# A change to a kernel

A Trainium2 kernel in raw Bass. Each change is traced through the code before it is run; then its result is given, and at the end why.

## The inputs

From the reference program:

~~~python
kernel_name = 'mk_vit_tower_d1_tok_img1024_r4_acc035'
~~~

The reference program's inputs, by name, type and shape:

~~~text
x: float32 [64, 3, 96, 96]
L0_tok_W1: float32 [768, 256]
L0_tok_b1: float32 [256]
L0_tok_W2: float32 [256, 256]
L0_tok_b2: float32 [256]
L0_attn_q_w: float32 [256, 256]
L0_attn_q_b: float32 [256]
L0_attn_k_w: float32 [256, 256]
L0_attn_k_b: float32 [256]
L0_attn_v_w: float32 [256, 256]
L0_attn_v_b: float32 [256]
L0_attn_o_w: float32 [256, 256]
L0_attn_o_b: float32 [256]
L0_ffn_task_ids: int32 [4]
L0_ffn_gw1: float32 [256, 512]
L0_ffn_gb1: float32 [512]
L0_ffn_gw2: float32 [512, 8]
L0_ffn_gb2: float32 [8]
L0_ffn_We1: float32 [8, 256, 512]
L0_ffn_be1: float32 [8, 512]
L0_ffn_We2: float32 [8, 512, 256]
L0_ffn_be2: float32 [8, 256]
L0_ffn_Ws1: float32 [256, 512]
L0_ffn_bs1: float32 [512]
L0_ffn_Ws2: float32 [512, 256]
L0_ffn_bs2: float32 [256]
~~~

## The kernel

This version passes the check below. Parts that the changes do not touch are left out, as marked.

~~~python
import concourse.bass as bass
from concourse import mybir
from contextlib import ExitStack
F32 = mybir.dt.float32
BF16 = mybir.dt.bfloat16
I32 = mybir.dt.int32
U32 = mybir.dt.uint32
ALU = mybir.AluOpType
ACT = mybir.ActivationFunctionType
AX = mybir.AxisListType
ds = bass.ds
P = 128
IMAGES, SEQ = 64, 36
D = 256
CD = D // P
KP = 768 // P
H, DH = 16, 16
HC = H // CD
HID = 512
CH = HID // P
E = 8
T = IMAGES * SEQ
NG = 3 * SEQ
GROUPS = -(-IMAGES // 3)
NL = T - (GROUPS - 1) * NG
ROW = D + 1 + E
REGION = T + P
DUMMY = E * REGION
TILES = 2 * T // P + E - 1
EPS = 1e-5
QUART = 4
C_ID = 0
C_MASK = C_ID + P
C_HEAD = C_MASK + NG
C_TRI = C_HEAD + HC
C_IOTA = C_TRI + P
C_BASE = C_IOTA + E
C_LT = C_BASE + E
C_J = C_LT + E * E
C_TOK = C_J + TILES * E
C_PADT = C_TOK + GROUPS
C_VALID = C_PADT + 1
C_N = C_VALID + 1
CHOOSE = 5
ROUTE = 16
PAIRS = GROUPS // 2
SENDS = 4
BLOCK = 32
VSTEP = DH + BLOCK
class Group:
    def __init__(self, turns, turn, r, count):
        self.turns, self.turn, self.r = turns, turn, r
        self.g = turn * turns + r
        self.par = r % 2
        known = isinstance(self.g, int)
        self.exists = not known or 0 <= self.g < count
        self.n = NL if known and self.g == GROUPS - 1 else NG
        self.n2 = NG + NL if known and self.g == PAIRS - 1 else 2 * NG
    def group(self, i):
        return Group(2, self.g, i, GROUPS)
    def is_number(self, g):
        return isinstance(self.g, int) and self.g == g
    def use(self, slots):
        return self.turn * (self.turns // slots) + self.r // slots + 1
def wait(engine, semaphore, value):
    if isinstance(value, int) and value <= 0:
        return
    engine.wait_ge(semaphore, value)
def wait_alone(engine, semaphore, value):
    if isinstance(value, int) and value <= 0:
        return
    engine.wait_ge(semaphore, value)
    if not isinstance(value, int):
        engine.nop(nofuse=True)
def pipeline(engine, step, depth, count=GROUPS, turns=2):
    start = -(-(depth + 2) // turns) * turns
    stop = (count - 1) // turns * turns
    def run(turn, u):
        step(lambda s: Group(turns, turn + (u - s) // turns, (u - s) % turns, count))
    for t in range(start):
        run(t // turns, t % turns)
    with engine.Fori(start // turns, stop // turns) as turn:
        for u in range(turns):
            run(turn, u)
    for t in range(stop, count + depth):
        run(t // turns, t % turns)
def head_at(i):
    c, s, b = i // HC, i // QUART % 2, i % QUART
    return c * HC + 2 * b + s
def spread(ap, shape):
    return ap.unsqueeze(1).broadcast_to(shape)
def spread_in(ap, shape):
    return ap.unsqueeze(2).broadcast_to(shape)
def vit_kernel(nc, a):
    ctx = ExitStack()
    with ctx:
        def sb(name, shape, dt=F32):
            return ctx.enter_context(nc.sbuf_tensor(name, shape, dt))
        def sem(name):
            return ctx.enter_context(nc.semaphore(name))
# ... lines 101 to 109 left out
        wv = wattn[:, CD * 2 * D:CD * 3 * D].rearrange("p (k n) -> p k n", k=CD)
# ... lines 111 to 144 left out
        def pair(*shape):
            return [piece(*shape), piece(*shape)]
# ... lines 147 to 150 left out
        q_t = pair(CD, NG)
# ... lines 152 to 160 left out
        xn_t = sb("xn_t", [P, CD, NG])
        k_t = sb("k_t", [P, CD, NG])
# ... lines 163 to 165 left out
        rsum_t = sb("rsum_t", [P, CD, NG])
# ... lines 167 to 182 left out
        before = [batch(E) for i in range(2)]
# ... lines 184 to 204 left out
        def late(*shape):
            n = shape[0] * (shape[1] if len(shape) > 1 else 1)
            v = routed[:, left[0]:left[0] + n]
            left[0] += n
            assert left[0] <= GROUPS * ROW
            return v if len(shape) == 1 else v.rearrange("p (c n) -> p c n", c=shape[0])
# ... lines 211 to 219 left out
        bank = [ctx.enter_context(nc.psum_tensor(f"bank{i}", [P, 512], F32)) for i in range(8)]
        def view(b, c, n):
            return bank[b][:, 0:c * NG].rearrange("p (c n) -> p c n", n=NG)[:, :, 0:n]
        S = {name: sem(name) for name in """
# ... lines 224 to 237 left out
        def _(sp):
            def load(dst, src, s, n=16):
                sp.dma_start(dst, src).then_inc(S[s], 16)
            load(w1, a["w1"], "w1_in")
            def load_patch(i):
                wait(sp, S["emb_done"], i * CD)
                src = a["patch"][ds(i * P, P), :]
                sp.dma_start(patch, src.rearrange("p (k n) -> p k n", k=KP)).then_inc(S["patch_in"], 16)
            load_patch(0)
            load(cols[:], a["cols"], "cols_in")
            load(const[:], a["const"], "const_in")
            load(w2, a["w2"], "w2_in")
            load(rows[:], a["rows"].broadcast_to([P, 4 * D]), "rows_in")
            load(wqk, a["wqk"], "wqk_in")
            load(wv, a["wv"], "wv_in")
            load(wo, a["wo"], "wo_in")
            load_patch(1)
            with sp.Fori(2, PAIRS) as i:
                load_patch(i)
            load(gw1[:], a["gw1"], "gw1_in")
            load(gw2[:], a["gw2"], "gw2_in")
            load(ws1[:], a["ws1"], "ws1_in")
            load(ws2[:], a["ws2"], "ws2_in")
            load(we1[:], a["we1"], "we1_in")
            sp.wait_ge(S["pv_done"], GROUPS)
            sp.wait_ge(S["rt_done"], GROUPS)
            load(we2, a["we2"], "late_in")
            sp.wait_ge(S["pad_set"], 1)
            sp.dma_start(a["slots"][DUMMY:DUMMY + P, :], pad[:]).then_inc(S["pads_in"], 16)
            sp.dma_start(a["acc"][T:T + P, :], pad[:, 0:D]).then_inc(S["acc_in"], 16)
            sp.wait_ge(S["tabled"], 1)
            for e in range(E):
                c = sp.value_load(count_i[0:1, e:e + 1], min_val=0, max_val=T)
                sp.dma_start(a["slots"][ds(c + e * REGION, P), :], pad[:]).then_inc(S["pads_in"], 16)
            sp.wait_ge(S["tabled"], 1)
            sp.wait_ge(S["sent_ready"], 1)
            load(be1r, a["be1"].broadcast_to([P, E * HID]), "late_in")
            load(be2r, a["be2"].broadcast_to([P, E * D]), "late_in")
            sp.wait_ge(S["pads_in"], 16 * (E + 1))
            for i in range(SENDS):
                sp.wait_ge(S[f"scatter{i}"], 16 * 2 * len(range(i, GROUPS, SENDS)))
            def tile_load(j, u):
                r = sp.value_load(table[0:1, ds(j, 1)], min_val=0, max_val=DUMMY)
                wait(sp, S["xet_done"], j - 3)
                wait(sp, S["meta_done"], j - 3)
                sp.dma_start(xe[u], a["slots"][ds(r, P), :]).then_inc(S[f"xe{u}_in"], 16)
            for j in range(4):
                tile_load(j, j)
            with sp.Fori(1, TILES // 4) as q:
                for u in range(4):
                    tile_load(q * 4 + u, u)
            for j in range(TILES // 4 * 4, TILES):
                tile_load(j, j % 4)
            sp.wait_ge(S["added"], 16 * TILES)
        @block.tensor
        def _(pe):
            mm = nc.tensor.matmul
            def embed(i, m, ks=range(KP)):
                pe.wait_ge(S["patch_in"], 16 * (i + 1))
                for k in ks:
                    last = mm(bank[3 - m][:, 0:2 * NG], w1[:, k, m * P:(m + 1) * P], patch[:, k, :],
                              start=k == 0, stop=k == KP - 1)
                if k == KP - 1:
                    last.then_inc(S["emb_done"], 1)
            def embed_ahead(G, ks):
                if G.exists and (not isinstance(G.turn, int) or G.turn + 1 < PAIRS):
                    wait(pe, S["probt_ready"], G.g * 4)
                    embed(G.turn + 1, G.r, ks)
            def token(G):
                n = G.n
                if G.is_number(0):
                    pe.wait_ge(S["w2_in"], 16)
                    pe.wait_ge(S["prep_dve"], 1)
                pe.wait_ge(S["silu_done"], G.turn + 1)
                wait(pe, S["v_ready"], G.g)
                for c in range(CD):
                    last = mm(bank[5][0:n, 0:D], silu[:, c, G.r * NG:G.r * NG + n], w2[:, c, :], start=c == 0, stop=c == CD - 1)
                last.then_inc(S["tok_done"], 1)
            def norm1_t(G):
                n = G.n
                if G.is_number(0):
                    pe.wait_ge(S["const_in"], 16)
                pe.wait_ge(S["ln1_done"], G.g + 1)
                wait(pe, S["rt_ready"], G.g - 1)
                for c in range(CD):
                    last = nc.tensor.transpose(bank[4][:, c * NG:c * NG + n], xn[0:n, c * P:(c + 1) * P],
                                               ident[0:n, 0:n])
                last.then_inc(S["t1_done"], 1)
            def project_qk(b, first, n):
                for c in range(CD):
                    m = first + c
                    for k in range(CD):
                        last = mm(bank[b][:, c * NG:c * NG + n], wqk[:, k, m * P:(m + 1) * P], xn_t[:, k, 0:n],
                                  start=k == 0, stop=k == CD - 1)
                last.then_inc(S["qk_done"], 1)
            def qkv(new, mid):
                G = new
                n = G.n
                if G.is_number(0):
                    for s in "wqk_in wv_in".split():
                        pe.wait_ge(S[s], 16)
                pe.wait_ge(S["xnt_ready"], G.g + 1)
                wait(pe, S["k_ready"], G.g)
                wait(pe, S["xn2t_ready"], G.g - 1)
                project_qk(6, CD, n)
                if mid.exists:
                    sums_t(mid)
                for k in range(CD):
                    last = mm(bank[5][0:n, 0:D], xn_t[:, k, 0:n], wv[:, k, :], start=k == 0, stop=k == CD - 1)
                last.then_inc(S["v_done"], 1)
                wait(pe, S["probt_ready"], G.g * 4)
                project_qk(0, 0, n)
            def scores(G):
                n = G.n
                pe.wait_ge(S["q_ready"], G.g + 1)
                for j in range(H // QUART):
                    pe.wait_ge(S["km_ready"], G.g * CD + j * QUART // HC + 1)
                    if j == 2:
                        pe.wait_ge(S["pre_done"], min(G.g + 3, CD * PAIRS) if isinstance(G.g, int) else G.g + 3)
                    wait(pe, S["probt_ready"], (G.g - 1) * 4 + j + 1)
                    o = view(j, QUART, n)[0:n]
                    c = j * QUART // HC
                    mm(o, q_t[G.par][:, c, 0:n], km[G.par][:, j * QUART:(j + 1) * QUART, 0:n], start=True,
                       stop=True).then_inc(S["score_done"], 1)
            def probs_t(G, j):
                n = G.n
                pe.wait_ge(S["exp_done"], G.g * 4 + j + 1)
                for i in range(QUART):
                    last = nc.tensor.transpose(bank[j][0:n, i * NG:i * NG + n], prob[0:n, j * QUART + i, 0:n],
                                               ident[0:n, 0:n])
                last.then_inc(S["pt_done"], 1)
            def values(G, j):
                n = G.n
                pe.wait_ge(S["v_ready"], G.g + 1)
                wait(pe, S["attt_ready"], G.g)
                c = j * QUART // HC
                pe.wait_ge(S["probt_ready"], G.g * 4 + j + 1)
                for b in range(QUART):
                    h, second = head_at(j * QUART + b), j % 2
                    at = DH + h * VSTEP - DH * second
                    last = mm(bank[7][b * BLOCK:(b + 1) * BLOCK, c * NG:c * NG + n],
                              v_wide[G.par][0:n, at:at + BLOCK], prob_t[0:n, j * QUART + b, 0:n],
                              start=not second, stop=bool(second))
                if j == H // QUART - 1:
                    last.then_inc(S["pv_done"], 1)
            def sums_t(G):
                n = G.n
                pe.wait_ge(S["rsum_done"], G.g * 3 + 3)
                nxt = min(G.g + 2, GROUPS) if isinstance(G.g, int) else G.g + 2
                pe.wait_ge(S["xnt_ready"], nxt)
                for c in range(CD):
                    last = nc.tensor.transpose(bank[4][:, (CD + c) * NG:(CD + c) * NG + n],
                                               rsum_w[0:n, c * HC:(c + 1) * HC, :].rearrange("p h d -> p (h d)"),
                                               ident[0:n, 0:n])
                last.then_inc(S["rt_done"], 1)
            def project(G):
                n = G.n
                if G.is_number(0):
                    pe.wait_ge(S["wo_in"], 16)
                pe.wait_ge(S["attt_ready"], G.g + 1)
                nxt = min(G.g + 2, GROUPS) if isinstance(G.g, int) else G.g + 2
                pe.wait_ge(S["k_ready"], nxt)
                wait(pe, S["xn2t_ready"], G.g)
                for c in range(CD):
                    last = mm(bank[6][0:n, 0:D], att_t[:, c, 0:n], wo[:, c, :], start=c == 0, stop=c == CD - 1)
                last.then_inc(S["o_done"], 1)
            def norm2_t(G):
                n = G.n
                pe.wait_ge(S["ln2_done"], G.g + 1)
                for c in range(CD):
                    last = nc.tensor.transpose(bank[6][:, c * NG:c * NG + n], xn2[0:n, c * P:(c + 1) * P],
                                               ident[0:n, 0:n])
                last.then_inc(S["t3_done"], 1)
            def hidden(G, w):
                n = G.n2
                for m in range(CH):
                    at = m % 2 * 2 * NG
                    for k in range(CD):
                        last = mm(bank[2 * G.par + m // 2][:, at:at + n], w[:, k, m * P:(m + 1) * P],
                                  xn2t_all[:, k, ds(G.g * 2 * NG, n)], start=k == 0, stop=k == CD - 1)
                return last
            def route_hidden(G):
                wait(pe, S["gelu_done"], G.g - 1)
                hidden(G, gw1).then_inc(S["gh_done"], 1)
            def start_b(i):
                pe.wait_ge(S["gw1_in"], 16)
                pe.wait_ge(S["xn2t_ready"], 2 * (i + 1))
                pe.wait_ge(S["probt_ready"], 4 * GROUPS)
                route_hidden(Group(2, 0, i, PAIRS))
            def step_a(at):
                new, mid, old = at(0), at(1), at(2)
                if mid.exists:
                    scores(mid)
                if old.exists:
                    project(old)
                if old.is_number(GROUPS - 1):
                    start_b(1)
                if mid.exists:
                    probs_t(mid, 0)
                if new.exists:
                    token(new)
                if mid.exists:
                    probs_t(mid, 1)
                    values(mid, 0)
                    probs_t(mid, 2)
                    values(mid, 1)
                    probs_t(mid, 3)
                    values(mid, 2)
                    values(mid, 3)
                embed_ahead(new, range(0, 2))
                if new.exists:
                    norm1_t(new)
                if old.exists:
                    norm2_t(old)
                embed_ahead(new, range(2, 4))
                if new.exists:
                    qkv(new, mid)
                elif mid.exists:
                    sums_t(mid)
                    start_b(0)
                embed_ahead(new, range(4, KP))
            pe.wait_ge(S["w1_in"], 16)
            for m in range(CD):
                embed(0, m)
            pipeline(pe, step_a, 2)
            def route_logits(G):
                n = G.n2
                pe.wait_ge(S["gelu_done"], G.g + 1)
                wait(pe, S["logit_out"], G.g - 1)
                for c in range(CH):
                    last = mm(bank[4 + G.par][0:E, 0:n], gw2[:, c, :], gh[G.par][:, c, 0:n], start=c == 0,
                              stop=c == CH - 1)
                last.then_inc(S["logit_done"], 1)
# ... lines 471 to 487 left out
            pe.wait_ge(S["xn2t_ready"], GROUPS)
            pe.wait_ge(S["rt_ready"], GROUPS)
            pe.wait_ge(S["attt_ready"], GROUPS)
            pipeline(pe, step_b, 2, PAIRS)
            def rank():
# ... lines 493 to 495 left out
                mm(ranks, ones[0:NG, 0:NG], before[1][0:NG].rearrange("p g e -> p (g e)"), start=False,
                   stop=True).then_inc(S["rank_done"], 1)
                mm(bank[7][0:1, 0:E], ones[0:NG, 0:1], count_all[0:NG, :], start=True, stop=True).then_inc(
                    S["totals_done"], 1)
            def shared_hidden(G):
                wait(pe, S["shgelu_done"], G.g - 1)
                hidden(G, ws1).then_inc(S["sh_done"], 1)
# ... lines 503 to 513 left out
            def step_c(at):
                if at(0).exists:
                    shared_hidden(at(0))
                if at(0).is_number(1):
                    rank()
                if at(1).exists:
                    shared_out(at(1))
            pe.wait_ge(S["ws1_in"], 16)
            pe.wait_ge(S["ws2_in"], 16)
            pe.wait_ge(S["gelu_done"], PAIRS)
            pipeline(pe, step_c, 1, PAIRS)
            pe.wait_ge(S["tabled"], 1)
            pe.wait_ge(S["we1_in"], 16)
            pe.wait_ge(S["late_in"], 48)
            pe.wait_ge(S["shgelu_done"], PAIRS)
            pe.wait_ge(S["acc_ready"], PAIRS)
            def expert_of(G):
                return pe.value_load(table[0:1, ds(G.g + TILES, 1)], min_val=0, max_val=E - 1)
# ... lines 532 to 562 left out
            def step_d(at):
# ... lines 564 to 568 left out
                    down(at(3))
                if at(2).exists:
                    hidden_t(at(2))
            pipeline(pe, step_d, 3, TILES, 4)
        @block.scalar
        def _(act):
            def act_tanh(G):
                wait(act, S["silu_done"], G.turn)
                act.wait_ge(S["pre_done"], (G.turn + 1) * CD)
                nc.scalar.activation(tanh_h[:], pre[:], ACT.Tanh, scale=0.5).then_inc(S["tanh_done"], 1)
            def act_rt(G):
                act.wait_ge(S["rt_done"], G.g + 1)
                nc.scalar.copy(rsum_t[:, :, 0:G.n], view(4, 2 * CD, G.n)[:, CD:, :]).then_inc(S["rt_ready"], 1)
            def act_exp(G, j):
                n = G.n
                act.wait_ge(S["diff_done"], G.g * 4 + j + 1)
                pj = prob[0:n, j * QUART:(j + 1) * QUART, 0:n]
                nc.scalar.activation(pj, pj, ACT.Exp, scale=DH ** -0.5).then_inc(S["exp_done"], 1)
            def act_probt(G, j):
                n = G.n
                act.wait_ge(S["pt_done"], G.g * 4 + j + 1)
                wait(act, S["pv_done"], G.g)
                nc.scalar.copy(prob_t[0:n, j * QUART:(j + 1) * QUART, 0:n], view(j, QUART, n)[0:n]).then_inc(
                    S["probt_ready"], 1)
            def act_xnt(G):
                act.wait_ge(S["t1_done"], G.g + 1)
                nc.scalar.copy(xn_t[:, :, 0:G.n], view(4, CD, G.n)).then_inc(S["xnt_ready"], 1)
            def act_xn2t(G):
                act.wait_ge(S["t3_done"], G.g + 1)
                nc.scalar.copy(xn2t_all[:, :, ds(G.g * NG, G.n)], view(6, CD, G.n)).then_inc(S["xn2t_ready"], 1)
            def act_qk(G, i, dst, b):
                n = G.n
                act.wait_ge(S["qk_done"], G.g * 2 + i + 1)
                for c in range(CD):
                    m = (1 - i) * CD + c
                    last = nc.scalar.activation(dst[:, c, 0:n], bank[b][:, c * NG:c * NG + n], ACT.Identity,
                                                bias=qkbc[:, m:m + 1])
                last.then_inc(S["q_ready" if i else "k_ready"], 1)
            def step_a(at):
                new, mid, old = at(0), at(1), at(2)
                if new.exists and new.r == 0:
                    act_tanh(new)
                if mid.exists:
                    act_exp(mid, 0)
                    act_exp(mid, 1)
                    act_probt(mid, 0)
                    act_exp(mid, 2)
                    act_probt(mid, 1)
                    act_exp(mid, 3)
                    act_probt(mid, 2)
                    act_probt(mid, 3)
                if new.exists:
                    act_xnt(new)
                if old.exists:
                    act_xn2t(old)
                if new.exists:
                    wait(act, S["km_ready"], new.g * CD)
                    act_qk(new, 0, k_t, 6)
                if mid.exists:
                    act_rt(mid)
                if new.exists:
                    act_qk(new, 1, q_t[new.par], 0)
            act.wait_ge(S["cols_in"], 16)
            nc.scalar.activation(warm[:], cols[:, 0:1], ACT.Tanh)
            pipeline(act, step_a, 2)
            def act_gelu(G):
                act.wait_ge(S["gh_done"], G.g + 1)
                wait(act, S["logit_done"], G.g - 1)
                gelu(G, ACT.Gelu, gb1c).then_inc(S["gelu_done"], 1)
            def gelu(G, function, bias):
                n = G.n2
                for m in range(CH):
                    at = m % 2 * 2 * NG
                    last = nc.scalar.activation(gh[G.par][:, m, 0:n], bank[2 * G.par + m // 2][:, at:at + n],
                                                function, bias=bias[:, m:m + 1])
                return last
            def step_b(at):
                if at(0).exists:
                    act_gelu(at(0))
            pipeline(act, step_b, 2, PAIRS)
            act.wait_ge(S["choose"], CHOOSE * GROUPS)
            nc.scalar.activation(num[0:NG], num[0:NG], ACT.Tanh, scale=0.5).then_inc(S["htanh_done"], 1)
            def act_shared(G):
                act.wait_ge(S["sh_done"], G.g + 1)
                act.wait_ge(S["logit_done"], PAIRS)
                wait(act, S["so_done"], G.g - 1)
                gelu(G, ACT.Gelu_apprx_tanh, bs1c).then_inc(S["shgelu_done"], 1)
            def acc_store(G):
                act.wait_ge(S["acc_ready"], G.g + 1)
                if G.n2 == 2 * NG:
                    src = resid[0:NG, ds(G.g * 2 * D, 2 * D)].rearrange("p (i d) -> p i d", i=2)
# ... lines 660 to 666 left out
            def step_c(at):
                if at(0).exists:
                    act_shared(at(0))
                if at(2).exists:
                    acc_store(at(2))
            pipeline(act, step_c, 2, PAIRS)
            def act_rows(G):
                act.wait_ge(S["xet_done"], G.g + 1)
                nc.scalar.copy(xe_t[G.par][:, :, :], bank[G.par][:, 0:D].rearrange("p (c n) -> p c n", c=CD)).then_inc(
                    S["xet_ready"], 1)
            def act_egelu(G):
                act.wait_ge(S["epre_done"], G.g + 1)
                wait(act, S["eht_done"], G.g - 1)
                nc.scalar.activation(ehid[G.par][:, :], epre[:, :], ACT.Gelu_apprx_tanh).then_inc(S["egelu_done"], 1)
            def step_d(at):
                if at(0).exists:
                    act_rows(at(0))
                if at(1).exists:
                    act_egelu(at(1))
            pipeline(act, step_d, 3, TILES, 4)
        @block.vector
        def _(dve):
            V = nc.vector
            dve.wait_ge(S["const_in"], 16)
            dve.wait_ge(S["w2_in"], 16)
            V.tensor_scalar(w2, w2, 0.5, None, ALU.mult)
            V.memset(ones[:], 1.0).then_inc(S["prep_dve"], 1)
            def dve_pre(i, m, done):
                dve.wait_ge(S["emb_done"], done)
                wait(dve, S["silu_done"], i)
                V.tensor_scalar(pre[:, m, :], bank[3 - m][:, 0:2 * NG], b1c[:, m:m + 1], None,
                                ALU.add).then_inc(S["pre_done"], 1)
            def pre_ahead(G):
                if not isinstance(G.turn, int) or G.turn + 1 < PAIRS:
                    dve_pre(G.turn + 1, G.r, G.g + CD + 1)
            def dve_silu(G):
                dve.wait_ge(S["tanh_done"], G.turn + 1)
                wait(dve, S["tok_done"], G.g)
                V.scalar_tensor_tensor(out=silu[:], in0=tanh_h[:], scalar=1.0, in1=pre[:],
                                       op0=ALU.add, op1=ALU.mult).then_inc(S["silu_done"], 1)
            def largest(G, j):
                n = G.n
                pj = prob[0:n, j * QUART:(j + 1) * QUART, 0:n]
                dve.wait_ge(S["score_done"], G.g * 4 + j + 1)
                wait(dve, S["pt_done"], (G.g - 1) * 4 + j + 1)
                wait(dve, S["rsum_done"], (G.g - 1) * 3 + 1)
                mask = spread(const[0:n, C_MASK:C_MASK + n], [n, QUART, n])
                V.tensor_tensor(pj, view(j, QUART, n)[0:n], mask, ALU.add).then_inc(S["mask_done"], 1)
                dve.wait_ge(S["mask_done"], G.g * 4 + j + 1)
                wait(dve, S["diff_done"], (G.g - 1) * 4 + j + 1)
                V.reduce_max(smax[0:n, j * QUART:(j + 1) * QUART], pj, AX.X).then_inc(S["smax_done"], 1)
            def dve_token(G):
                n = G.n
                dve.wait_ge(S["tok_done"], G.g + 1)
                wait(dve, S["base_done"], G.g)
                V.tensor_tensor(tok[0:n, :], bank[5][0:n, 0:D], b2r[0:n, :], ALU.add).then_inc(S["ln1_stat"], 1)
                wait_alone(dve, S["ln1_stat"], G.g * 3 + 1)
                V.bn_stats(stat[0:n, 0, :], tok[0:n, :]).then_inc(S["ln1_stat"], 1)
                wait_alone(dve, S["ln1_stat"], G.g * 3 + 2)
                V.bn_aggr(mv[0:n, 0, :], stat[0:n, 0:1, :]).then_inc(S["ln1_stat"], 1)
            def dve_norm1(G):
                n = G.n
                dve.wait_ge(S["ln1_rstd"], G.g * 2 + 2)
                wait(dve, S["t1_done"], G.g)
                V.tensor_scalar(xn[0:n, :], tok[0:n, :], mv[0:n, 0, 0:1], rstd[0:n, 0, :], ALU.subtract,
                                ALU.mult).then_inc(S["ln1_done"], 1)
            def dve_residual(G):
                n = G.n
                r = resid[0:n, ds(G.g * D, D)]
                dve.wait_ge(S["o_done"], G.g + 1)
                dve.wait_ge(S["base_done"], G.g + 1)
                V.tensor_tensor(r, bank[6][0:n, 0:D], r, ALU.add).then_inc(S["x1_done"], 1)
                wait_alone(dve, S["x1_done"], G.g + 1)
                V.bn_stats(stat[0:n, 1, :], r).then_inc(S["ln2_stat"], 1)
                wait_alone(dve, S["ln2_stat"], G.g * 2 + 1)
                V.bn_aggr(mv[0:n, 1, :], stat[0:n, 1:2, :]).then_inc(S["ln2_stat"], 1)
            def dve_norm2(G):
                n = G.n
                dve.wait_ge(S["ln2_rstd"], G.g * 2 + 2)
                wait(dve, S["t3_done"], G.g)
                wait(dve, S["routed_ready"], G.g)
                V.tensor_scalar(xn2[0:n, :], resid[0:n, ds(G.g * D, D)], mv[0:n, 1, 0:1], rstd[0:n, 1, :],
                                ALU.subtract, ALU.mult).then_inc(S["ln2_done"], 1)
            def dve_sums(G):
                n = G.n
                r = S["rsum_done"]
                dve.wait_ge(S["exp_done"], G.g * 4 + 4)
                for c in range(CD):
                    last = V.reduce_sum(rsum[0:n, c * HC:(c + 1) * HC].rearrange("p (b s) -> p s b", s=2),
                                        prob[0:n, c * HC:(c + 1) * HC, 0:n].rearrange("p (s b) k -> p s b k", s=2),
                                        AX.X)
                last.then_inc(r, 1)
                dve.wait_ge(r, G.g * 3 + 1)
                V.reciprocal(rsum[0:n, :], rsum[0:n, :]).then_inc(r, 1)
                dve.wait_ge(r, G.g * 3 + 2)
                wait(dve, S["rt_done"], G.g)
                V.tensor_copy(rsum_w[0:n, :, :], spread_in(rsum[0:n, :], [n, H, DH])).then_inc(r, 1)
            def dve_attention(G):
                n = G.n
                dve.wait_ge(S["pv_done"], G.g + 1)
                dve.wait_ge(S["rt_ready"], G.g + 1)
                wait(dve, S["o_done"], G.g)
                V.tensor_tensor(att_t[:, :, 0:n], view(7, CD, n), rsum_t[:, :, 0:n], ALU.mult).then_inc(
                    S["attt_ready"], 1)
            def dve_values(G):
                n = G.n
                dve.wait_ge(S["v_done"], G.g + 1)
                dst = v_wide[G.par][0:n, DH:].rearrange("p (h d) -> p h d", d=VSTEP)[:, :, 0:DH]
                V.tensor_tensor(dst, bank[5][0:n, 0:D].rearrange("p (h d) -> p h d", d=DH),
                                vbr[0:n, :].rearrange("p (h d) -> p h d", d=DH), ALU.add).then_inc(S["v_ready"], 1)
            def step_a(at):
                new, mid, old = at(0), at(1), at(2)
                if mid.exists:
                    largest(mid, 0)
                    largest(mid, 1)
                if new.exists and new.r == 0:
                    dve_silu(new)
                if mid.exists:
                    largest(mid, 2)
                    largest(mid, 3)
                if old.exists:
                    dve_residual(old)
                if new.exists:
                    dve_token(new)
                if old.exists:
                    dve_norm2(old)
                if new.exists:
                    dve_norm1(new)
                if mid.exists:
                    dve_sums(mid)
                if mid.exists:
                    dve_attention(mid)
                if new.exists:
                    dve_values(new)
                    pre_ahead(new)
            dve.wait_ge(S["cols_in"], 16)
            dve.wait_ge(S["rows_in"], 16)
            dve.wait_ge(S["v_zeroed"], 1)
            for m in range(CD):
                dve_pre(0, m, CD)
            pipeline(dve, step_a, 2)
            def dve_logits(G):
                wait(dve, S["logitt_done"], G.g - 1)
                dve.wait_ge(S["logit_done"], G.g + 1)
                V.tensor_scalar(logit_t[G.par][:, 0:G.n2], bank[4 + G.par][0:E, 0:G.n2], gb2c, None,
                                ALU.add).then_inc(S["logit_out"], 1)
            def choose(pair, i):
                G = pair.group(i)
# ... lines 815 to 821 left out
                V.max_index(whose[0:n, :], order[0:n, :], logit[0:n, :]).then_inc(r, 1)
                V.tensor_scalar(of_group(num, E, G), logit[0:n, :], order[0:n, 0:1], None, ALU.subtract).then_inc(r, 1)
                dve.wait_ge(r, G.g * CHOOSE + 4)
                V.tensor_copy(of_group(topf, 2, G), whose[0:n, 0:2]).then_inc(r, 1)
            def of_group(x, width, G):
                return x[0:G.n].rearrange("p g e -> p (g e)")[:, ds(G.g * width, width)]
            def step_b(at):
                if at(1).exists:
                    dve_logits(at(1))
                if at(2).exists:
                    choose(at(2), 0)
                    choose(at(2), 1)
# ... lines 834 to 838 left out
            def dve_shared(pair):
# ... lines 840 to 845 left out
                for i in range(2):
                    G = pair.group(i)
# ... lines 848 to 852 left out
            def after(instruction):
                nth[0] += 1
                instruction.then_inc(rt, 1)
                dve.wait_ge(rt, nth[0])
# ... lines 857 to 893 left out
            def then(instruction):
                done[0] += 1
                instruction.then_inc(st, 1)
                dve.wait_ge(st, done[0])
            def by_expert(x):
                return spread(x, [1, TILES, E])
# ... lines 900 to 921 left out
            def table_sums():
                then(V.tensor_tensor(tb[3], tb[0], tb[2], ALU.mult))
                then(V.tensor_tensor(tb[4], tb[0], by_expert(const[0:1, C_IOTA:C_IOTA + E]), ALU.mult))
                then(V.reduce_sum(table_f[:, 0:TILES], tb[3], AX.X))
                then(V.reduce_sum(table_f[:, TILES:2 * TILES], tb[4], AX.X))
            def table_idle():
                then(V.reduce_sum(table_f[:, 2 * TILES:], tb[0], AX.X))
                then(V.tensor_scalar(table_f[:, 2 * TILES:], table_f[:, 2 * TILES:], -float(DUMMY), float(DUMMY),
                                     ALU.mult, ALU.add))
                then(V.tensor_tensor(table_f[:, 0:TILES], table_f[:, 0:TILES], table_f[:, 2 * TILES:], ALU.add))
                V.tensor_copy(table[:, :], table_f[:, 0:2 * TILES]).then_inc(S["tabled"], 1)
            def build(pair, i):
                G, slot = pair.group(i), 2 * pair.par + i
                n = G.n
                wait(dve, S[f"scatter{slot}"], (pair.use(2) - 1) * 32)
                V.tensor_copy(sent[slot][0:n, :], routed[0:n, ds(G.g * ROW, ROW)])
                V.tensor_copy(slot_now[slot][0:n, :], slot_f[0:n, ds(G.g * 2, 2)]).then_inc(S["sent_ready"], 1)
# ... lines 939 to 948 left out
            def expert_of(G):
                return dve.value_load(table[0:1, ds(G.g + TILES, 1)], min_val=0, max_val=E - 1)
# ... lines 951 to 960 left out
            def dve_eht(G):
                dve.wait_ge(S["eht_done"], G.g + 1)
                V.tensor_copy(ehid_t[G.par][:, :, :],
                              bank[4 + G.par][:, :].rearrange("p (c n) -> p c n", c=CH)).then_inc(S["eht_ready"], 1)
            def dve_ey(G):
# ... lines 966 to 971 left out
                dve.wait_ge(S["ey_steps"], G.g * 2 + 1)
                V.tensor_scalar(eout[G.par][:, :], ey[:, :], egate[G.r][:, :], None, ALU.mult).then_inc(
                    S["ey_steps"], 1)
            def step_d(at):
# ... lines 976 to 984 left out
        def _(pool):
            G_ = nc.gpsimd
# ... lines 987 to 993 left out
            pool.wait_ge(S["rows_in"], 16)
            def pool_rstd(G, i, stat_sem, steps, rstd_sem):
                n = G.n
                wait_alone(pool, S[stat_sem], (G.g + 1) * steps)
                G_.tensor_scalar(rstd[0:n, i, :], mv[0:n, i, 1:2], EPS, None, ALU.add).then_inc(S[rstd_sem], 1)
                pool.wait_ge(S[rstd_sem], G.g * 2 + 1)
                G_.tensor_tensor(rstd[0:n, i, :], rstd[0:n, i, :], expo[0:n, :], ALU.pow).then_inc(S[rstd_sem], 1)
            def pool_below(G, j):
                n = G.n
                pj = prob[0:n, j * QUART:(j + 1) * QUART, 0:n]
                pool.wait_ge(S["smax_done"], G.g * 4 + j + 1)
                G_.tensor_tensor(pj, pj, spread_in(smax[0:n, j * QUART:(j + 1) * QUART], [n, QUART, n]),
                                 ALU.subtract).then_inc(S["diff_done"], 1)
            def pool_base(G):
                n = G.n
                G_.tensor_tensor(resid[0:n, ds(G.g * D, D)], tok[0:n, :], obr[0:n, :], ALU.add).then_inc(
                    S["base_done"], 1)
            def pool_keep(G):
                n = G.n
                r = resid[0:n, ds(G.g * D, D)]
                wait_alone(pool, S["ln2_done"], G.g + 1)
                G_.tensor_copy(routed[0:n, ds(G.g * ROW, D)], xn2[0:n, :]).then_inc(S["routed_ready"], 1)
                G_.tensor_tensor(r, r, bs2r[0:n, :], ALU.add).then_inc(S["pool_steps"], 1)
            def pool_keys(G):
                n = G.n
                pool.wait_ge(S["k_ready"], G.g + 1)
                for c in range(CD):
                    last = G_.tensor_tensor(km[G.par][:, c * HC:(c + 1) * HC, 0:n],
                                            spread(k_t[:, c, 0:n], [P, HC, n]),
                                            spread_in(const[:, C_HEAD:C_HEAD + HC], [P, HC, n]), ALU.mult)
                    last.then_inc(S["km_ready"], 1)
            def step_a(at):
                new, mid, old = at(0), at(1), at(2)
                if mid.exists:
                    for j in range(H // QUART):
                        pool_below(mid, j)
                if old.exists:
                    pool_rstd(old, 1, "ln2_stat", 2, "ln2_rstd")
                if new.exists:
                    pool_rstd(new, 0, "ln1_stat", 3, "ln1_rstd")
                if new.exists:
                    pool_base(new)
                if old.exists:
                    pool_keep(old)
                if new.exists:
                    pool_keys(new)
            pipeline(pool, step_a, 2)
            def send(G):
                n = G.n
                wait_alone(pool, S["sent_ready"], G.g + 1)
                for k in range(2):
                    G_.indirect_dma_start(
                        out=a["slots"],
                        out_offset=bass.IndirectOffsetOnAxis(ap=slot_now[G.r][0:n, k:k + 1], axis=0),
                        in_=sent[G.r][0:n, :], in_offset=None).then_inc(S[f"scatter{G.r}"], 16)
            def step_c(at):
                if at(0).exists:
                    send(at(0))
            pipeline(pool, step_c, 1, GROUPS, SENDS)
            def add_rows(G):
                pool.wait_ge(S["ey_steps"], (G.g + 1) * 2)
                wait_alone(pool, S["added"], G.g * 16)
                G_.indirect_dma_start(
                    out=a["acc"], out_offset=bass.IndirectOffsetOnAxis(ap=etok[G.r][:, 0:1], axis=0),
                    in_=eout[G.par][:, :], in_offset=None, compute_op=ALU.add).then_inc(S["added"], 16)
            def step_d(at):
                if at(3).exists:
                    add_rows(at(3))
            pool.wait_ge(S["acc_in"], 16 * (PAIRS + 1 + 1))
            pipeline(pool, step_d, 3, TILES, 4)
            pool.wait_ge(S["added"], 16 * TILES)
# ... lines 1065 to 1083 left out
def kernel(**inputs):
# ... lines 1085 to 1088 left out
    C, G, PS = 3, 6, 16
    def chunks(w):
        return np.ascontiguousarray(w.reshape(-1, P, w.shape[-1]).transpose(1, 0, 2))
# ... lines 1092 to 1117 left out
    a = {k[3:]: nc.dram_tensor(k, v.shape, F32, kind="ExternalInput").ap() for k, v in arrays.items()}
    a["slots"] = nc.dram_tensor("slots", [DUMMY + P, ROW], F32, kind="Internal").ap()
    a["acc"] = nc.dram_tensor("out_acc", [T + P, D], F32, kind="ExternalOutput").ap()
# ... lines 1121 to 1124 left out
~~~

## The check

Each version is built for the chip and then run in the instruction-level simulator with its race detector on. The run must end, and the outputs must be finite and agree with the reference within bounds. A version can fail by a data race, a semaphore race, a deadlock, NaN or inf, wrong values, a read of memory that it has not written, or a refusal by the build. The simulator fills memory that was never written with NaN and refuses most reads of bytes that still belong to an earlier tile.

## Change 1, to the kernel above

~~~diff
--- before.py
+++ after.py
@@ -72,9 +72,9 @@
     engine.wait_ge(semaphore, value)
     if not isinstance(value, int):
         engine.nop(nofuse=True)
-def pipeline(engine, step, depth, count=GROUPS, turns=2):
+def pipeline(engine, step, depth, count=GROUPS, turns=2, reach=0):
     start = -(-(depth + 2) // turns) * turns
-    stop = (count - 1) // turns * turns
+    stop = (count - 1 - reach) // turns * turns
     def run(turn, u):
         step(lambda s: Group(turns, turn + (u - s) // turns, (u - s) % turns, count))
     for t in range(start):
@@ -84,6 +84,15 @@
             run(turn, u)
     for t in range(stop, count + depth):
         run(t // turns, t % turns)
+def ahead(G):
+    number = G.g + 3
+    if isinstance(number, int) and number >= CD * PAIRS:
+        return None
+    return number, G.turn + 1 + G.r, 1 - G.r
+def silu_due(G):
+    return G.exists and G.r == 1 and (not isinstance(G.turn, int) or G.turn + 1 < PAIRS)
+def at_most(value, most):
+    return min(value, most) if isinstance(value, int) else value
 def head_at(i):
     c, s, b = i // HC, i // QUART % 2, i % QUART
     return c * HC + 2 * b + s
@@ -300,16 +309,16 @@
                 if k == KP - 1:
                     last.then_inc(S["emb_done"], 1)
             def embed_ahead(G, ks):
-                if G.exists and (not isinstance(G.turn, int) or G.turn + 1 < PAIRS):
+                if G.exists and ahead(G):
                     wait(pe, S["probt_ready"], G.g * 4)
-                    embed(G.turn + 1, G.r, ks)
+                    embed(*ahead(G)[1:], ks)
             def token(G):
                 n = G.n
                 if G.is_number(0):
                     pe.wait_ge(S["w2_in"], 16)
                     pe.wait_ge(S["prep_dve"], 1)
                 pe.wait_ge(S["silu_done"], G.turn + 1)
-                wait(pe, S["v_ready"], G.g)
+                wait(pe, S["rt_ready"], G.g - 1)
                 for c in range(CD):
                     last = mm(bank[5][0:n, 0:D], silu[:, c, G.r * NG:G.r * NG + n], w2[:, c, :], start=c == 0, stop=c == CD - 1)
                 last.then_inc(S["tok_done"], 1)
@@ -318,7 +327,7 @@
                 if G.is_number(0):
                     pe.wait_ge(S["const_in"], 16)
                 pe.wait_ge(S["ln1_done"], G.g + 1)
-                wait(pe, S["rt_ready"], G.g - 1)
+                wait(pe, S["k_ready"], G.g)
                 for c in range(CD):
                     last = nc.tensor.transpose(bank[4][:, c * NG:c * NG + n], xn[0:n, c * P:(c + 1) * P],
                                                ident[0:n, 0:n])
@@ -330,30 +339,29 @@
                         last = mm(bank[b][:, c * NG:c * NG + n], wqk[:, k, m * P:(m + 1) * P], xn_t[:, k, 0:n],
                                   start=k == 0, stop=k == CD - 1)
                 last.then_inc(S["qk_done"], 1)
-            def qkv(new, mid):
-                G = new
-                n = G.n
+            def keys(G):
                 if G.is_number(0):
-                    for s in "wqk_in wv_in".split():
-                        pe.wait_ge(S[s], 16)
+                    pe.wait_ge(S["wqk_in"], 16)
                 pe.wait_ge(S["xnt_ready"], G.g + 1)
-                wait(pe, S["k_ready"], G.g)
+                project_qk(4, CD, G.n)
+            def queries(G):
+                wait(pe, S["probt_ready"], G.g * 4)
+                project_qk(0, 0, G.n)
+            def own_values(G):
+                n = G.n
+                if G.is_number(0):
+                    pe.wait_ge(S["wv_in"], 16)
                 wait(pe, S["xn2t_ready"], G.g - 1)
-                project_qk(6, CD, n)
-                if mid.exists:
-                    sums_t(mid)
                 for k in range(CD):
-                    last = mm(bank[5][0:n, 0:D], xn_t[:, k, 0:n], wv[:, k, :], start=k == 0, stop=k == CD - 1)
+                    last = mm(bank[6][0:n, 0:D], xn_t[:, k, 0:n], wv[:, k, :], start=k == 0, stop=k == CD - 1)
                 last.then_inc(S["v_done"], 1)
-                wait(pe, S["probt_ready"], G.g * 4)
-                project_qk(0, 0, n)
             def scores(G):
                 n = G.n
                 pe.wait_ge(S["q_ready"], G.g + 1)
                 for j in range(H // QUART):
                     pe.wait_ge(S["km_ready"], G.g * CD + j * QUART // HC + 1)
                     if j == 2:
-                        pe.wait_ge(S["pre_done"], min(G.g + 3, CD * PAIRS) if isinstance(G.g, int) else G.g + 3)
+                        pe.wait_ge(S["pre_done"], at_most(G.g + 4, CD * PAIRS))
                     wait(pe, S["probt_ready"], (G.g - 1) * 4 + j + 1)
                     o = view(j, QUART, n)[0:n]
                     c = j * QUART // HC
@@ -383,10 +391,9 @@
             def sums_t(G):
                 n = G.n
                 pe.wait_ge(S["rsum_done"], G.g * 3 + 3)
-                nxt = min(G.g + 2, GROUPS) if isinstance(G.g, int) else G.g + 2
-                pe.wait_ge(S["xnt_ready"], nxt)
+                pe.wait_ge(S["ln1_done"], at_most(G.g + 2, GROUPS))
                 for c in range(CD):
-                    last = nc.tensor.transpose(bank[4][:, (CD + c) * NG:(CD + c) * NG + n],
+                    last = nc.tensor.transpose(bank[5][:, c * NG:c * NG + n],
                                                rsum_w[0:n, c * HC:(c + 1) * HC, :].rearrange("p h d -> p (h d)"),
                                                ident[0:n, 0:n])
                 last.then_inc(S["rt_done"], 1)
@@ -395,8 +402,7 @@
                 if G.is_number(0):
                     pe.wait_ge(S["wo_in"], 16)
                 pe.wait_ge(S["attt_ready"], G.g + 1)
-                nxt = min(G.g + 2, GROUPS) if isinstance(G.g, int) else G.g + 2
-                pe.wait_ge(S["k_ready"], nxt)
+                pe.wait_ge(S["v_ready"], at_most(G.g + 2, GROUPS))
                 wait(pe, S["xn2t_ready"], G.g)
                 for c in range(CD):
                     last = mm(bank[6][0:n, 0:D], att_t[:, c, 0:n], wo[:, c, :], start=c == 0, stop=c == CD - 1)
@@ -426,6 +432,10 @@
                 route_hidden(Group(2, 0, i, PAIRS))
             def step_a(at):
                 new, mid, old = at(0), at(1), at(2)
+                if new.exists:
+                    token(new)
+                if new.is_number(0):
+                    embed(1, 0)
                 if mid.exists:
                     scores(mid)
                 if old.exists:
@@ -434,32 +444,34 @@
                     start_b(1)
                 if mid.exists:
                     probs_t(mid, 0)
-                if new.exists:
-                    token(new)
-                if mid.exists:
                     probs_t(mid, 1)
                     values(mid, 0)
                     probs_t(mid, 2)
                     values(mid, 1)
+                if new.exists:
+                    norm1_t(new)
+                if mid.exists:
                     probs_t(mid, 3)
                     values(mid, 2)
                     values(mid, 3)
-                embed_ahead(new, range(0, 2))
-                if new.exists:
-                    norm1_t(new)
+                if new.exists:
+                    keys(new)
+                embed_ahead(new, range(0, 3))
+                if mid.exists:
+                    sums_t(mid)
+                if new.exists:
+                    queries(new)
+                embed_ahead(new, range(3, KP))
                 if old.exists:
                     norm2_t(old)
-                embed_ahead(new, range(2, 4))
-                if new.exists:
-                    qkv(new, mid)
-                elif mid.exists:
-                    sums_t(mid)
+                if new.exists:
+                    own_values(new)
+                if mid.is_number(GROUPS - 1):
                     start_b(0)
-                embed_ahead(new, range(4, KP))
             pe.wait_ge(S["w1_in"], 16)
             for m in range(CD):
                 embed(0, m)
-            pipeline(pe, step_a, 2)
+            pipeline(pe, step_a, 2, reach=2)
             def route_logits(G):
                 n = G.n2
                 pe.wait_ge(S["gelu_done"], G.g + 1)
@@ -572,13 +584,13 @@
             pipeline(pe, step_d, 3, TILES, 4)
         @block.scalar
         def _(act):
-            def act_tanh(G):
-                wait(act, S["silu_done"], G.turn)
-                act.wait_ge(S["pre_done"], (G.turn + 1) * CD)
+            def act_tanh(i):
+                wait(act, S["silu_done"], i)
+                act.wait_ge(S["pre_done"], (i + 1) * CD)
                 nc.scalar.activation(tanh_h[:], pre[:], ACT.Tanh, scale=0.5).then_inc(S["tanh_done"], 1)
             def act_rt(G):
                 act.wait_ge(S["rt_done"], G.g + 1)
-                nc.scalar.copy(rsum_t[:, :, 0:G.n], view(4, 2 * CD, G.n)[:, CD:, :]).then_inc(S["rt_ready"], 1)
+                nc.scalar.copy(rsum_t[:, :, 0:G.n], view(5, CD, G.n)).then_inc(S["rt_ready"], 1)
             def act_exp(G, j):
                 n = G.n
                 act.wait_ge(S["diff_done"], G.g * 4 + j + 1)
@@ -606,30 +618,32 @@
                 last.then_inc(S["q_ready" if i else "k_ready"], 1)
             def step_a(at):
                 new, mid, old = at(0), at(1), at(2)
-                if new.exists and new.r == 0:
-                    act_tanh(new)
+                if silu_due(new):
+                    act_tanh(new.turn + 1)
                 if mid.exists:
                     act_exp(mid, 0)
                     act_exp(mid, 1)
                     act_probt(mid, 0)
                     act_exp(mid, 2)
                     act_probt(mid, 1)
+                if new.exists:
+                    act_xnt(new)
+                if mid.exists:
                     act_exp(mid, 3)
                     act_probt(mid, 2)
                     act_probt(mid, 3)
                 if new.exists:
-                    act_xnt(new)
+                    wait(act, S["km_ready"], new.g * CD)
+                    act_qk(new, 0, k_t, 4)
+                if mid.exists:
+                    act_rt(mid)
+                if new.exists:
+                    act_qk(new, 1, q_t[new.par], 0)
                 if old.exists:
                     act_xn2t(old)
-                if new.exists:
-                    wait(act, S["km_ready"], new.g * CD)
-                    act_qk(new, 0, k_t, 6)
-                if mid.exists:
-                    act_rt(mid)
-                if new.exists:
-                    act_qk(new, 1, q_t[new.par], 0)
             act.wait_ge(S["cols_in"], 16)
             nc.scalar.activation(warm[:], cols[:, 0:1], ACT.Tanh)
+            act_tanh(0)
             pipeline(act, step_a, 2)
             def act_gelu(G):
                 act.wait_ge(S["gh_done"], G.g + 1)
@@ -697,11 +711,12 @@
                 V.tensor_scalar(pre[:, m, :], bank[3 - m][:, 0:2 * NG], b1c[:, m:m + 1], None,
                                 ALU.add).then_inc(S["pre_done"], 1)
             def pre_ahead(G):
-                if not isinstance(G.turn, int) or G.turn + 1 < PAIRS:
-                    dve_pre(G.turn + 1, G.r, G.g + CD + 1)
-            def dve_silu(G):
-                dve.wait_ge(S["tanh_done"], G.turn + 1)
-                wait(dve, S["tok_done"], G.g)
+                if ahead(G):
+                    number, i, m = ahead(G)
+                    dve_pre(i, m, number + 1)
+            def dve_silu(i):
+                dve.wait_ge(S["tanh_done"], i + 1)
+                wait(dve, S["tok_done"], i * 2)
                 V.scalar_tensor_tensor(out=silu[:], in0=tanh_h[:], scalar=1.0, in1=pre[:],
                                        op0=ALU.add, op1=ALU.mult).then_inc(S["silu_done"], 1)
             def largest(G, j):
@@ -772,39 +787,42 @@
                 n = G.n
                 dve.wait_ge(S["v_done"], G.g + 1)
                 dst = v_wide[G.par][0:n, DH:].rearrange("p (h d) -> p h d", d=VSTEP)[:, :, 0:DH]
-                V.tensor_tensor(dst, bank[5][0:n, 0:D].rearrange("p (h d) -> p h d", d=DH),
+                V.tensor_tensor(dst, bank[6][0:n, 0:D].rearrange("p (h d) -> p h d", d=DH),
                                 vbr[0:n, :].rearrange("p (h d) -> p h d", d=DH), ALU.add).then_inc(S["v_ready"], 1)
             def step_a(at):
                 new, mid, old = at(0), at(1), at(2)
+                if new.exists:
+                    dve_token(new)
                 if mid.exists:
                     largest(mid, 0)
                     largest(mid, 1)
-                if new.exists and new.r == 0:
-                    dve_silu(new)
+                if new.exists:
+                    dve_norm1(new)
+                if new.is_number(0):
+                    dve_pre(1, 0, 3)
                 if mid.exists:
                     largest(mid, 2)
                     largest(mid, 3)
                 if old.exists:
                     dve_residual(old)
-                if new.exists:
-                    dve_token(new)
+                if mid.exists:
+                    dve_sums(mid)
                 if old.exists:
                     dve_norm2(old)
-                if new.exists:
-                    dve_norm1(new)
-                if mid.exists:
-                    dve_sums(mid)
+                if silu_due(new):
+                    dve_silu(new.turn + 1)
                 if mid.exists:
                     dve_attention(mid)
                 if new.exists:
+                    pre_ahead(new)
                     dve_values(new)
-                    pre_ahead(new)
             dve.wait_ge(S["cols_in"], 16)
             dve.wait_ge(S["rows_in"], 16)
             dve.wait_ge(S["v_zeroed"], 1)
             for m in range(CD):
                 dve_pre(0, m, CD)
-            pipeline(dve, step_a, 2)
+            dve_silu(0)
+            pipeline(dve, step_a, 2, reach=2)
             def dve_logits(G):
                 wait(dve, S["logitt_done"], G.g - 1)
                 dve.wait_ge(S["logit_done"], G.g + 1)
@@ -1024,19 +1042,18 @@
                     last.then_inc(S["km_ready"], 1)
             def step_a(at):
                 new, mid, old = at(0), at(1), at(2)
+                if new.exists:
+                    pool_rstd(new, 0, "ln1_stat", 3, "ln1_rstd")
                 if mid.exists:
                     for j in range(H // QUART):
                         pool_below(mid, j)
                 if old.exists:
                     pool_rstd(old, 1, "ln2_stat", 2, "ln2_rstd")
                 if new.exists:
-                    pool_rstd(new, 0, "ln1_stat", 3, "ln1_rstd")
-                if new.exists:
                     pool_base(new)
+                    pool_keys(new)
                 if old.exists:
                     pool_keep(old)
-                if new.exists:
-                    pool_keys(new)
             pipeline(pool, step_a, 2)
             def send(G):
                 n = G.n
~~~

### Trace

1. Hunks in order.
   - `pipeline` gains `reach`; `ahead`, `silu_due` and `at_most` are new.
   - `embed_ahead` follows `ahead` (banks 2/3, `patch`).
   - `token` trades `v_ready` for `rt_ready` (bank 5). `norm1_t` trades `rt_ready` for `k_ready` (bank 4).
   - `qkv` splits into `keys` (bank 4), `queries` (bank 0) and `own_values` (bank 6).
   - `scores` waits for `pre_done` G.g+4.
   - `sums_t` moves to bank 5 with an `ln1_done` wait. `project` waits for `v_ready`.
   - Tensor `step_a` is reordered, with an extra `embed(1, 0)`.
   - Scalar: `act_tanh(i)`, `act_rt` from bank 5, keys from bank 4, new order.
   - Vector: `pre_ahead`, `dve_silu(i)`, `dve_values` from bank 6, new order. Pool: new order.

2. Loop bounds. GROUPS=22, PAIRS=11. Tensor and Vector: start 4, stop 19//2*2=18, so turns 2..8 run in the loop (t=4..17) and t=18..23 is unrolled. Scalar and Pool keep stop 20. Could the unclipped symbolic `ahead` overshoot? The largest looped g is 17, number 20 < 22. At g=18 the number is 21; at g=19 it is 22 and gives None. Scalar's looped `silu_due` reaches turn 9, hence i=10 < 11. Vector's unrolled g=19 also gives i=10, and g=21 gives none on either engine. Both sides produce tanh/silu 0..10.

3. Embedding index. number = 2·turn+r+3, i = turn+1+r, m = 1−r, so 2i+m = number. g=0 gives (1,1), g=1 gives (2,0), g=2 gives (2,1), g=18 gives (10,1). Numbers 0 and 1 come before the pipeline and 2 is `embed(1, 0)` in step 0. All 22 appear once. Vector matches: `dve_pre(1, 0, 3)`, then `dve_pre(i, m, number + 1)`. `emb_done` and `pre_done` both count number+1.

4. `patch` is one buffer. `load_patch(i)` waits `emb_done` 2i. Embed number 2i−1 runs in step 2i−4 (i=2: step 0) and number 2i in step 2i−3 (step 1). The load is released a step early, with one patch load in flight, so `patch_in` 16(i+1) is exact. `load_patch(1)` needs only emb_done 2, so step 0's extra embed is served.

5. Banks 3/2 for embed. Number 2 writes bank 3 in step 0. Is number 0 drained? `token(0)` waits silu_done 1, which follows tanh and pre_done 2. In step t, number t+3 reuses the bank of number t+1; `scores(t-1)` earlier on the queue waited pre_done t+3, which covers it. Probability data in these banks is covered by `wait(pe, S["probt_ready"], G.g * 4)`. Next, scores of group M in step M+1 wait pre_done M+4, exactly what `pre_ahead(M)` gives in step M. At M=18 the cap gives 22, and number 21 was made at g=18.
   The split at k=3 has `sums_t` (bank 5) and `queries` (bank 0) between its halves. The Trainium skill's PSUM page says `first_mm` clears bits only in its own bank's quadrants, so the partial sum in bank 2/3 survives.

6. `pre`, `tanh_h`, `silu`. `act_tanh(1)` in step 1 waits silu_done 1 and pre_done 4; number 3 was added in step 0. `dve_silu(1)` waits tok_done 2, and token 1 opens tensor step 1. Then `pre_ahead(1)` has i=2 and waits silu_done 2, already issued because silu precedes it in the list. `token(2)` waits silu_done 2. In general silu(i) lands in step 2i−1 and the first reader is in step 2i. Overwriting `silu` waits for tokens 0..2i−1, its last readers; overwriting `pre` waits for its silu, which itself follows its tanh.

7. Bank 5: token, then `sums_t`. Token g waits rt_ready g−1, the copy of group g−2 made in step g−1. `sums_t(M)` waits ln1_done M+2, so `dve_token(M+1)` has read the bank; for M=21 the cap 22 suffices. Token g against `dve_token(g-1)`: `norm1_t(g-1)` waited ln1_done g. No two engines meet here.

8. Bank 4: transposes, then keys. `keys(G)` waits xnt_ready G+1, so the copy is finished. `norm1_t(G)` waits k_ready G, so the last key drain is finished. The dropped rt_ready guarded sums no longer in this bank. Rank-phase logits use banks 4/5 after `rt_ready` 22; k_ready 22 was implied by `km_ready` in `scores(21)`.

9. Bank 6: project(t−2), norm2_t(t−2), own_values(t). `project` waits v_ready t and xn2t_ready t−2. `norm2_t` waits ln2_done, after the residual read. `own_values(t)` waits xn2t_ready t−1. In step 1 that wait vanishes: could `own_values(1)` overwrite bank 6 under `dve_values(0)`? `values(0, 0)` on the tensor queue waits v_ready 1 before it. Closed. Step 23 caps v_ready at 22, reached in step 21.

10. Single SBUF buffers. `xn_t` g is overwritten after t1_done g+2. That transpose follows `own_values(g)` on the tensor queue, and the TensorE page says matmuls complete in program order. `k_t` keeps km_ready 2g. `km` and `q_t` by parity are rewritten after qk_done of g, issued after scores g−2. `v_wide` waits v_done of g, after values g−2. `tok` keeps base_done, and tok_done g+1 follows `norm1_t(g-1)`, hence the normalisation read. `rsum_t` for M waits rt_done M+1, after `project(M-1)` took attt_ready M. `rsum_w` keeps rt_done.

11. Is there a cycle in a middle step t?
    - Vector token needs only tensor token; Pool's first job gives ln1_rstd; norm1 needs t1_done t from before.
    - Scalar xnt sits before exp 3. It needs `norm1_t`, which sits after values 1, which need probt 0 and 1 and exp 2, all earlier on Scalar.
    - exp 3 needs Pool difference 3, from `largest(mid, 3)`, ahead of residual on Vector.
    - Residual needs project; project needs attention(t−2) and values(t−1), both from step t−1.
    - `dve_sums` needs exp 3. `sums_t` needs that and the ready patch. rt then waits behind keys, whose km_ready 2t is a step old.
    - norm2 needs rstd on Pool and routed_ready t−2, from step t−1. norm2_t, xn2t, own_values and dve_values follow in that order.
    - `pool_keys` needs k_ready, which waits on no `pool_keep` of this step.
    Steps 0 and 1 only remove waits. No cycle appears.

12. Tail. `start_b(0)` runs for mid 21 in step 22, still after `sums_t(21)`; `start_b(1)` runs in step 23. Waits probt_ready 88 and, through scores, pre_done 22 cover banks 0..3. `norm2_t(20)` now follows rt_done 22, which lets SP load `we2`; the unseen layout could matter, but `xn2` was already used by `norm2_t(21)` after that point, so no buffer class is newly exposed.

13. Operands: `view(5, CD, n)` is [128, 2, n], matching `rsum_t`. Bank 6 takes 256 columns and bank 4 takes 216, each within 512 fp32. No allocation grows, and Pool gets no PSUM operand.

14. Weighing. No fault was found in any step. The riskiest new access is `own_values` in bank 6 shared with project and norm2_t, closed by `pe.wait_ge(S["v_ready"], at_most(G.g + 2, GROUPS))`, by the xn2t_ready wait, and in step 1 by the v_ready wait in `values`. The forecast is that it passes.

Verdict before the run: it passes the check (chance of passing: 90 in 100).

### Result

The version passed the check.

## Why change 1 passed

A near version deadlocked:

~~~text
DeadlockException: Deadlock detected!
simulate(): machine quiescent with 30 timeline(s) still parked — deadlock:
  core 0 I-1066: parked on SemWait { wait: SyncWait { sync_type: semaphore, id: 114, ant_name: Some("patch_in"), wait_mode: sem_ge_reg, wait_value: None, wait_reg: Some("PE_tmp_1063") }, receive_overhead_ns: 29 }
  core 0 I-3192: parked on SemWait { wait: SyncWait { sync_type: semaphore, id: 145, ant_name: Some("rt_done"), wait_mode: sem_ge_reg, wait_value: None, wait_reg: Some("Activation_tmp_3101") }, receive_overhead_ns: 8 }
[cut]
~~~

From that version to this one:

~~~diff
--- before.py
+++ after.py
@@ -73,7 +73,7 @@
     if not isinstance(value, int):
         engine.nop(nofuse=True)
-def pipeline(engine, step, depth, count=GROUPS, turns=2):
+def pipeline(engine, step, depth, count=GROUPS, turns=2, reach=0):
     start = -(-(depth + 2) // turns) * turns
-    stop = (count - 1) // turns * turns
+    stop = (count - 1 - reach) // turns * turns
     def run(turn, u):
         step(lambda s: Group(turns, turn + (u - s) // turns, (u - s) % turns, count))
@@ -472,5 +472,5 @@
             for m in range(CD):
                 embed(0, m)
-            pipeline(pe, step_a, 2)
+            pipeline(pe, step_a, 2, reach=2)
             def route_logits(G):
                 n = G.n2
@@ -823,5 +823,5 @@
                 dve_pre(0, m, CD)
             dve_silu(0)
-            pipeline(dve, step_a, 2)
+            pipeline(dve, step_a, 2, reach=2)
             def dve_logits(G):
                 wait(dve, S["logitt_done"], G.g - 1)
~~~

`ahead(G)` clips only when `number` is an int; inside `Fori` it is symbolic and is never clipped. The code rule: every trip of that loop must need no clipping. With `reach=2`, `stop` is (22−1−2)//2·2 = 18, so the loop runs turns 2..8. Its largest group is 17, giving number 20 and patch 10. Groups 18 and 19 are unrolled: 18 gives number 21, the last, and 19 gives `None`.

The near version lacks `reach` on the tensor and vector pipelines. There `stop` is 20, and turn 9, r=1 gives group 19, number 22 and i = 9+1+1 = 11. `pe.wait_ge(S["patch_in"], 16 * (i + 1))` then asks for 192, while `load_patch(0)`, `load_patch(1)` and `sp.Fori(2, PAIRS)` deliver 11·16 = 176. This fits I-1066, parked on `patch_in` with a register value. That `embed_ahead(new, range(0, 3))` stands before `sums_t(mid)`, so `rt_done` 19 never comes, and `act_rt` (I-3192) parks. The register values are not printed, so group 19 is likely, though the printed counts leave no earlier shortfall.

The original kernel looked only to `G.turn + 1`: at turn 9 that is patch 10, so its loop to 20 was safe.

On a chip. No chip run of this version is shown, and a pass in the simulator leaves that open.

The trace in hindsight. Step 2 decided it: looped groups end at 17, number 20, with 18 and 19 unrolled. Step 3 confirms 22 embeddings, each once. The near version's hang supports this bound.

Step 11, "Vector token needs only tensor token", is false: `dve_token` also has `wait(dve, S["base_done"], G.g)`, met by `pool_base` a step earlier. Also in step 11, "Steps 0 and 1 only remove waits" is false: step 0 adds `embed(1, 0)`, waiting `patch_in` 32, and `dve_pre(1, 0, 3)`, waiting `emb_done` 3. Neither slip changes the finding.

Step 12 rests partly on the left-out layout of `we2`; the pass settles that doubt for the simulator only. Step 14 names bank 6 as riskiest; the loop bound was the likelier break.

To carry over. When a software pipeline looks further ahead and its clipping works only on Python ints, compute the index of the last symbolic trip on each engine and compare it with the number of loads actually issued.
